# A change to a kernel

A Trainium2 kernel in raw Bass. Each change is traced through the code before it is run; then its result is given, and at the end why.

## The inputs

The reference program's inputs, by name, type and shape:

~~~text
x: float32 [8, 256, 128]
ctx_1024: float32 [8, 64, 128]
L0_attn_W_Q: float32 [16, 64, 128]
L0_attn_W_K: float32 [16, 64, 128]
L0_attn_W_V: float32 [16, 64, 128]
L0_attn_W_O: float32 [16, 128, 64]
L0_xattn_Wq: float32 [128, 128]
L0_xattn_bq: float32 [128]
L0_xattn_Wk: float32 [128, 128]
L0_xattn_bk: float32 [128]
L0_xattn_Wv: float32 [128, 128]
L0_xattn_bv: float32 [128]
L0_xattn_Wo: float32 [128, 128]
L0_xattn_bo: float32 [128]
L0_ffn_router_w: float32 [128, 14]
L0_ffn_rms_w: float32 [14, 128]
L0_ffn_w1: float32 [14, 128, 256]
L0_ffn_w2: float32 [14, 256, 128]
L0_ffn_rms_w_s: float32 [2, 128]
L0_ffn_w1_s: float32 [2, 128, 256]
L0_ffn_w2_s: float32 [2, 256, 128]
L1_attn_W_q: float32 [512, 128]
L1_attn_W_k: float32 [512, 128]
L1_attn_W_v: float32 [128, 128]
L1_attn_W_alpha_w: float32 [512, 128]
L1_attn_W_alpha_b: float32 [512]
L1_attn_W_o: float32 [128, 128]
L1_xattn_Wq: float32 [128, 128]
L1_ffn_router_w: float32 [64, 128]
L1_ffn_e_bias: float32 [64]
L1_ffn_Wg: float32 [64, 128, 64]
L1_ffn_Wu: float32 [64, 128, 64]
L1_ffn_Wd: float32 [64, 64, 128]
L1_ffn_SWg: float32 [128, 128]
L1_ffn_SWu: float32 [128, 128]
L1_ffn_SWd: float32 [128, 128]
~~~

## The kernel

This version passes the check below. Parts that the changes do not touch are left out, as marked.

~~~python
import math
from contextlib import ExitStack
import numpy as np
import concourse.bass as bass
from concourse import mybir
from concourse.alu_op_type import AluOpType as ALU
ACT = mybir.ActivationFunctionType
AX = mybir.AxisListType
F32 = mybir.dt.float32
F32R = mybir.dt.float32r
I32 = mybir.dt.int32
U32 = mybir.dt.uint32
# ... lines 13 to 19 left out
NC_ = N // CH
# ... lines 21 to 25 left out
E1, I1, K1 = 64, 64, 8
# ... lines 27 to 33 left out
def decoder_program(nc, a, out):
# ... lines 35 to 40 left out
    COUNTS_ON = {
# ... lines 42 to 65 left out
        "tok_done": ("halves", 1),
# ... lines 67 to 84 left out
    def sem(name):
        name = COUNTS_ON[name][0] if name in COUNTS_ON else name
        if name not in sems:
            sems[name] = ctx.enter_context(nc.semaphore(name))
        return sems[name]
    def on(name, n):
        return COUNTS_ON[name][1] + n
    def sb(name, shape, dt=F32, scope=ctx):
        return scope.enter_context(nc.sbuf_tensor(name, shape, dt))
    with ctx:
# ... lines 95 to 125 left out
        wql = sb("wql", [128, 128], F32R)
        wrh = sb("wrh", [128, 128], F32R)
        wrl = sb("wrl", [128, 128], F32R)
        wr_in = sb("wr_in", [128, E0R])
        abias = sb("abias", [1, CH])
        abr = sb("abr", [128, CH], F32R)
        onesr = sb("onesr", [128, 128], F32R)
        wo1 = sb("wo1", [128, 128])
        wqe = sb("wqe", [128, 2, 128])
        KK = sb("KK", [128, B * SC])
        vE = sb("vE", [64, B, 128])
        wr1_in = sb("wr1_in", [128, E1])
        wr1h = sb("wr1h", [128, 128], F32R)
        wr1l = sb("wr1l", [128, 128], F32R)
        ebias = sb("ebias", [128, E1])
        wsh = sb("wsh", [128, 384])
# ... lines 142 to 148 stand in the diff
        wd_in = sb("wd_in", [128, 3 * CH + 128], F32, sw)
        wdh = sb("wdh", [128, 3 * CH + 128], F32R, sw)
        wdl = sb("wdl", [128, 3 * CH + 128], F32R, sw)
        pidx = sb("pidx", [128, 2, T], U32, sw)
        gAB = sb("gAB", [128, 2, T], F32, sw)
        keep = sb("keep", [128, 2 * T * 128], F32, sw)
        eqP = keep[:, :].rearrange("p (s t r) -> p s t r", s=2, t=T)
        R = H1 * S
        r0b = [keep[:, n * R:n * R + R] for n in range(2)]
        sa = ExitStack()
        Mh = sb("Mh", [128, H0 * 128], F32R, sa)
        Ml = sb("Ml", [128, H0 * 128], F32R, sa)
        NVh = sb("NVh", [128, H0 * 128], F32R, sa)
        NVl = sb("NVl", [128, H0 * 128], F32R, sa)
        xall = sb("xall", [128, (B + 1) * S], F32, sa)
        xh = [sb(f"xh{k}", [128, S], F32R, sa) for k in range(2)]
# ... lines 165 to 285 left out
        SCo = sb("SCo", [128, T, E1], F32, sf)
        SF = sb("SF", [128, T, E1], F32, sf)
        h1 = sb("h1", [128, T * 8, 4], F32, sf)
        l1 = sb("l1", [128, T * 8, 4], F32, sf)
        h2 = sb("h2", [128, T * 8, 2], F32, sf)
        l2 = sb("l2", [128, T * 8, 2], F32, sf)
        t2 = sb("t2", [128, T * 8, 2], F32, sf)
        h3 = sb("h3", [128, T * 8, 1], F32, sf)
        l3 = sb("l3", [128, T * 8, 1], F32, sf)
        t3 = sb("t3", [128, T * 8, 1], F32, sf)
        GS = sb("GS", [128, T, 12], F32, sf)
        F8 = sb("F8", [128, T, 8], F32, sf)
        FR = sb("FR", [128, T, 8], F32, sf)
        GR = sb("GR", [128, T, 12], F32, sf)
        gm = sb("gm", [128, T, 8], F32, sf)
        FM = sb("FM", [128, T, E1], F32, sf)
        FRP = sb("FRP", [128, T, E1], F32, sf)
        fs = sb("fs", [128, T], F32, sf)
        fi = sb("fi", [128, T], F32, sf)
        GI1 = sb("GI1", [128, T, 128], F32R, sf)
# ... lines 306 to 311 left out
        FU = sb("FU", [128, 2, CH], F32, sf)
        SG16 = sb("SG16", [128, 16, CH], F32, sf)
        U4 = sb("U4", [128, 4, CH], F32, sf)
        FH = sb("FH", [128, 4, CH], F32, sf)
        FHH = sb("FHH", [128, 4, CH], F32R, sf)
        FHL = sb("FHL", [128, 4, CH], F32R, sf)
        OT1 = U4[:, :, :].rearrange("p a c -> p (a c)")
        GW = [GI1[:, :, :].rearrange("p t d -> p (t d)").bitcast(F32), sb("GW", [128, N], F32, sf)]
        sf.close()
        SG = [SG16[:, k, :] for k in range(16)]
        SF2 = SF[:, :, :].rearrange("p t e -> p (t e)")
        UE = ([U4[:, k % 4, :] for k in range(8)] + [GW[1][:, k * CH:k * CH + CH] for k in range(4)]
              + [FU[:, k, :] for k in range(2)] + [SF2[:, k * CH:k * CH + CH] for k in range(2)])
        NEG = -3e38
        SLOT_TOK = bank(7)[:, 256:256 + NT]
        RANK, TOTAL = bank(6)[:, 0:E0R * T], bank(6)[:, 256:256 + E0R * T]
# ... lines 328 to 334 stand in the diff
        xrows = nc.dram_tensor("xrows", (N, 128), F32, kind="Internal").ap()
        yrows = nc.dram_tensor("yrows", (NT * 128, 128), F32, kind="Internal").ap()
        w3s = nc.dram_tensor("w3s", (E1 // 2, 128, 768), F32, kind="Internal").ap()
        block = ctx.enter_context(nc.Block())
        def piece(q):
            r, h = q // 2, q % 2
            return (h * 128, 128) if r == 0 else (256 + h * 256, 256)
        def scores(par, q):
            r, h = q // 2, q % 2
            c = (2 * par + r) * CH + h * (128 if r == 0 else 256)
            return PS[:, c:c + (128 if r == 0 else 256)]
        PTP = bank(4, CH, 2).rearrange("p (a c) -> p a c", a=2)[:, :, 0:384]
        UB, OB = bank(6), bank(7)
        def fold_bank(n):
            return bank(4 + n % 4)
        def bias(n, w):
            return brow[:, n * 128:n * 128 + 128].rearrange("p (o d) -> p o d", o=1).to_broadcast([128, w, 128])
        def cols(start, n):
            return slice(start, start + n) if isinstance(start, int) else ds(start, n)
# ... lines 354 to 362 left out
        def ln_stats(dve, n, c, src=None):
# ... lines 364 to 373 left out
            ln_shift(dve, turn(n, c), slice(4 * c, 4 * c + 4))
# ... lines 375 to 378 left out
        def ln_factors(pool, n, c):
            cc, k = slice(2 * c, 2 * c + 2) if n == 2 else slice(4 * c, 4 * c + 4), turn(n, c)
# ... lines 381 to 396 left out
        def ln_hi(act, n, c):
            act.wait_ge(sem("ln_T"), turn(n, c) + 1)
            act.activation(XTh[:, c * CH:c * CH + CH], ln_bank(n, c), ACT.Copy).then_inc(sem("ln_hi"), 1)
        def ln_lo(dve, n, c):
            dve.wait_ge(sem("ln_hi"), turn(n, c) + 1)
            dve.tensor_tensor(XTl[:, c * CH:c * CH + CH], ln_bank(n, c), XTh[:, c * CH:c * CH + CH].bitcast(F32),
                              ALU.subtract).then_inc(sem("ln_lo"), 1)
# ... lines 404 to 432 left out
        def _(sp):
# ... lines 434 to 444 left out
            for name, dst in (("wd", wd_in), ("abias", abias), ("wo1", wo1), ("wqe", wqe), ("wr1", wr1_in),
                              ("ebias", ebias), ("wsh", wsh)):
                sp.dma_start(dst[tuple([slice(None)] * len(dst.shape))], a[name]).then_inc(sem("l1_in"), 16)
# ... lines 448 to 491 left out
            for g in range(1, B):
# ... lines 493 to 496 left out
                sp.dma_start(Wb[g % 2][:, :].rearrange("p (h t) -> p h t", h=H1),
                             by_batch[g:g + 1, :, :].to_broadcast([128, H1, S])).then_inc(sem(f"decay_in{g % 2}"), 16)
# ... lines 499 to 501 left out
            def gates_in(j, s, half):
                for e in range(2):
                    cc = slice(half * 2 * CH, half * 2 * CH + 2 * CH)
                    sp.dma_start(GW[s][64 * e:64 * e + 64, cc],
                                 coef[cols(j * 2 + e, 1), cc].to_broadcast([64, 2 * CH])).then_inc(sem(f"gates_in{s}{half}"), 16)
# ... lines 507 to 529 left out
            with sp.Fori(2, E1 // 8 - 1) as i:
                for s in range(4):
                    next_gates(i * 4 + s, s, True)
            for s in range(4):
                next_gates(E1 // 2 - 4 + s, s, s < 2)
# ... lines 535 to 537 left out
            for r in range(2):
                sp.wait_ge(sem("last_rows"), on("last_rows", 2 * r + 2))
                tt = slice(T - 4 + 2 * r, T - 2 + 2 * r)
# ... lines 541 to 543 left out
        def _(pool):
# ... lines 545 to 569 left out
            def divide(g, k):
                slot, par = (k - 1) % 4, (k - 1) % 2
                pool.wait_ge(sem("rl_done"), g + 1)
                for r, w in ((0, 128), (1, 256)):
                    v = P[:, slot, 256 * r:256 * r + 2 * w].rearrange("p (h c) -> p h c", h=2)
                    f = rl[:, par, 2 * r:2 * r + 2].rearrange("p (h o) -> p h o", o=1).to_broadcast([128, 2, w])
                    last = pool.tensor_tensor(v, v, f, ALU.mult)
                last.then_inc(sem("norm_done"), 1)
            def split(i, m, raw, w):
                pool.wait_ge(sem(f"split_out{m % 2}"), i * SPLITS // 2 * 16 + m // 2 * 16)
                pool.tensor_tensor(WS[m % 2][:, 0:w], raw, ones[:, 0:1].to_broadcast([128, w]), ALU.mult).then_inc(sem("w_rounded"), 1)
            def split_rest(i, m, raw, w):
                pool.wait_ge(sem("w_rounded"), i * SPLITS + m + 1)
                pool.tensor_tensor(WS[m % 2][:, w:2 * w], raw, WS[m % 2][:, 0:w].bitcast(F32), ALU.subtract).then_inc(sem("split_done"), 1)
            def split_step(i, k):
# ... lines 585 to 592 left out
                elif r == 2:
                    pool.wait_ge(sem(f"split_out{m % 2}"), i * SPLITS // 2 * 16 + m // 2 * 16)
                    pool.tensor_tensor(WS[m % 2][:, 0:HID].bitcast(F32), WR[m % 2][:, 0:HID],
                                       rw[:, cols(i * 4 + q, 1)].to_broadcast([128, HID]), ALU.mult).then_inc(sem("w_rounded"), 1)
# ... lines 597 to 622 left out
            for c in range(NC_):
                cc = slice(c * CH, c * CH + CH)
                pool.wait_ge(sem("q_elu"), 2 * c + 2)
                pool.tensor_tensor(SQ[:, cc], Q[:, cc], Q[:, cc], ALU.mult).then_inc(sem("q_sq"), 1)
            for c in range(NC_):
                cc = slice(4 * c, 4 * c + 4)
# ... lines 629 to 638 left out
            pool.tensor_copy(iotaR[:, :, :], iota128[:, :].rearrange("p (r o) -> p r o", o=1).to_broadcast([128, 128, T])).then_inc(sem("route_consts"), 1)
# ... lines 640 to 647 left out
            def rows_back(b):
                for s, y in enumerate((GA, GB)):
# ... lines 650 to 664 left out
            for b in range(4):
                pool.tensor_copy(dsel[b][:, :, :], sel32[:, 8 * b:8 * b + 8].rearrange("p (h o) -> p h o", o=1)
                                 .to_broadcast([64, H1, 128])).then_inc(sem("dsel_done"), 1)
# ... lines 668 to 672 left out
                    ln_factors(pool, 3, (g - 5) // 2)
                d, f, r0 = dfb[g % 2], gb[g % 2], r0b[g % 2]
                for h in range(2):
                    pool.wait_ge(sem("sgn_done"), 2 * g + h + 1)
                    pool.wait_ge(sem("abs_done"), 2 * g + h + 1)
                    pool.tensor_tensor(later(f, h), later(f, h), later(d, h), ALU.mult).then_inc(sem("signed_done"), 1)
                for h in range(2) if g < B - 1 else (1,):
                    pool.wait_ge(sem("signed_done"), 2 * g + h + 3)
                    pool.tensor_tensor(later(f, h), later(f, h), later(r0, h), ALU.add).then_inc(sem("floor_done"), 1)
            for c in (2, 3):
                ln_factors(pool, 3, c)
            for h in range(2):
                tt = slice(8 * h, 8 * h + 8)
                pool.wait_ge(sem("es_step"), 10 + 2 * h)
                pool.tensor_tensor(SE[:, tt, :], SE[:, tt, :], el[:, tt].rearrange("p (t o) -> p t o", o=1).to_broadcast([128, 8, SC]),
                                   ALU.mult).then_inc(sem("e_prob"), 1)
# ... lines 689 to 695 stand in the diff
            pool.memset(scratch[:, 22:23], 0.0).then_inc(sem("fhh_done"), 1)
            pool.memset(scratch[:, 23:24], 0.0).then_inc(sem("fhl_done"), 2)
# ... lines 698 to 704 stand in the diff
                pool.tensor_tensor(SG[k], SG[k], UE[k], ALU.mult).then_inc(sem("f_early"), 1)
# ... lines 706 to 716 stand in the diff
                    pool.wait_ge(sem("sh_down"), on("sh_down", c - 1))
                pool.tensor_tensor(FHL[:, c % 2, :], FH[:, c % 2, :], FHH[:, c % 2, :].bitcast(F32), ALU.subtract).then_inc(sem("sh_hl"), 1)
            early_product(0)
            early_product(1)
            shared_rest(0)
            early_product(2)
            early_product(3)
# ... lines 724 to 753 stand in the diff
                act.activation(dst, fold_bank(n), ACT.Copy, scale=1.0 if n < 4 else -1.0 / math.sqrt(DH)).then_inc(sem("fold_hi"), 1)
            for n in range(4):
                fold_high(n)
            act.wait_ge(sem("ctx_dve"), CTX_DVE["ck_biased"])
            act.activation(ce[:, :, :], ck[:, :, :], ACT.Exp).then_inc(sem("ctx_act"), 1)
            act.activation(wqh[:, :], wx[:, 3, :], ACT.Copy).then_inc(sem("ctx_act"), 1)
            for n in range(4, 8):
                fold_high(n)
            def split_x(b, slot):
                act.activation(xh[slot][:, :], xall[:, ds(b * S, S)] if not isinstance(b, int) else xall[:, b * S:b * S + S],
                               ACT.Copy).then_inc(sem("xh_done"), 1)
            act.wait_ge(sem("xT_in"), 16)
            act.wait_ge(sem("consts"), 8)
            split_x(0, 0)
            act.wait_ge(sem("ctx_pool"), CTX_POOL["kn_done"])
            act.wait_ge(sem("ctx_pe"), CTX_PE["g2_ready"])
            for b in range(B):
                src = bank(2 + b % 2)[:, b // 2 * 128:b // 2 * 128 + 128]
                act.activation(G2[:, b, :], src, ACT.Copy, scale=kn[:, b:b + 1]).then_inc(sem("ctx_act"), 1)
# ... lines 773 to 780 left out
            with act.Fori(0, B // 2) as i:
                for k in range(STEPS):
                    g = i * STEPS + k
                    act.wait_ge(sem("u_ready"), g + 1)
                    act.activation(Uh[:, :], UB, ACT.Copy).then_inc(sem("u_hi"), 1)
# ... lines 786 to 788 left out
                    act.activation(VO[:, t, 4 * q4:4 * q4 + 4, :], UB, ACT.Copy).then_inc(sem("vo_done"), 1)
# ... lines 790 to 803 left out
            act.activation(kTe[:, :], bank(0), ACT.Copy).then_inc(sem("ctx_act"), 1)
            act.wait_ge(sem("ctx_pe"), CTX_PE["ve_ready"])
            act.activation(vE[:, :, :], bank(1, CH, 2)[0:64, :].rearrange("p (b d) -> p b d", b=B), ACT.Copy).then_inc(sem("ctx_act"), 1)
            act.wait_ge(sem("ctx_pe"), CTX_PE["kk_ready"])
            act.activation(KK[:, :], bank(3), ACT.Copy, scale=1.0 / math.sqrt(D)).then_inc(sem("ctx_act"), 1)
# ... lines 809 to 812 left out
            def scaled_T(c):
                act.wait_ge(sem("ln_T"), NC_ + c + 1)
                act.activation(XTs[:, c * CH:c * CH + CH], bank(c), ACT.Copy).then_inc(sem("ln_hi"), 1)
# ... lines 816 to 824 left out
            def shared_sum(c):
                act.wait_ge(sem("down_done"), 4 * c + 4 if c >= 2 else 8)
                act.activation(OT[:, c * CH:c * CH + CH], bank(c), ACT.Copy).then_inc(sem("sums_out"), 1)
# ... lines 828 to 843 left out
            def slot_out(j):
# ... lines 845 to 847 left out
                act.activation(Y[j % RING][:, :], slot_y, ACT.Copy).then_inc(sem("yt_done"), 1)
# ... lines 849 to 866 left out
            def pair_hi(b):
                act.wait_ge(sem("ln_T"), turn(2, b) + 1)
                act.activation(XTh[:, b * S:b * S + S], XT2, ACT.Copy).then_inc(sem("ln_hi"), 1)
            def query_and_decay(t):
# ... lines 871 to 879 left out
                act.activation(QS[:, p, :], QB, ACT.Copy, scale=1.0 / math.sqrt(64)).then_inc(sem("qs_done"), 1)
# ... lines 881 to 885 left out
            def decay_in(q, src):
                act.wait_ge(sem("ab_T"), q + 1)
                act.activation(AB[:, :, :], src[0:32, :].rearrange("p (n t) -> p n t", n=2), ACT.Copy).then_inc(sem("ab_in"), 1)
# ... lines 889 to 893 left out
            def decay_high(q):
                act.wait_ge(sem("wu_ready"), q + 1)
                act.activation(WUr[q][0:32, :, :], wu[q][:, :, :], ACT.Copy).then_inc(sem("wu_hi"), 1)
            def first_weights(h):
                act.wait_ge(sem("w_bc"), h + 1)
                act.activation(half(Wb[0], h), FW, ACT.Copy).then_inc(sem("w0_out"), 1)
# ... lines 900 to 921 left out
            def state_out(b):
                act.wait_ge(sem("y1_done"), b + 1)
                act.activation(X[:, 2 * b:2 * b + 2, :], y_bank(b).rearrange("p (t d) -> p t d", t=2), ACT.Copy).then_inc(sem("y_out"), 1)
# ... lines 925 to 946 left out
            def rows_T(c):
                act.wait_ge(sem("ln_T"), turn(3, c) + 1)
                act.activation(XTf[:, c * CH:c * CH + CH], ln_bank(3, c), ACT.Copy).then_inc(sem("ln_hi"), 1)
# ... lines 950 to 959 left out
            for c in range(NC_):
                act.wait_ge(sem("e_pe"), c + 1)
                act.activation(PE_T[:, c * CH:c * CH + CH], bank(c)[0:64, :], ACT.Copy).then_inc(sem("e_act"), 1)
            act.preload_act_table(ACT.Sigmoid)
            in_turn(lambda c: ln_norm(act, 4, c), lambda c: ln_hi(act, 4, c), 1)
            for c in range(NC_):
                act.wait_ge(sem("router_T"), c + 1)
                act.activation(FL[:, c * CH:c * CH + CH], bank(4 + c)[0:64, :], ACT.Copy).then_inc(sem("router_out"), 1)
                if c % 2:
                    h = c // 2
                    act.wait_ge(sem("logits_T"), NC_ + h + 1)
                    act.activation(SCo[:, 8 * h:8 * h + 8, :], bank(4 + h).rearrange("p (t e) -> p t e", e=E1),
                                   ACT.Sigmoid).then_inc(sem("f_exp"), 1)
            def early_out(k):
                act.wait_ge(sem("g_ready"), k + 1)
                act.activation(SG[k], bank(4), ACT.Silu).then_inc(sem("fg_done"), 1)
                act.wait_ge(sem("fu_ready"), k + 1)
# ... lines 977 to 985 stand in the diff
                act.activation(FG[:, c % 2, :], bank(6), ACT.Silu).then_inc(sem("sh_sg"), 1)
                for k in EARLY[c]:
                    early_out(k)
                act.wait_ge(sem("sh_h"), on("sh_h", c + 1))
# ... lines 990 to 998 stand in the diff
            def coef_out(c):
                act.wait_ge(sem("gates_T"), NC_ + c + 1)
                act.activation(FL[:, c * CH:c * CH + CH], bank(4 + c % 2 * 2)[0:64, :], ACT.Copy).then_inc(sem("coef_T"), 1)
            def round_f(U, k):
                act.wait_ge(sem("fh_done"), U + 1)
                act.activation(FHH[:, (k - 1) % 4, :], FH[:, (k - 1) % 4, :], ACT.Copy).then_inc(sem("fhh_done"), 1)
            act.wait_ge(sem("sh_down"), on("sh_down", NC_))
            for k in range(1, 16):
                if k in (2, 3, 4, 5):
                    coef_out(k - 2)
                round_f(k, k % 8)
                if k in EARLY_LATE:
                    early_out(EARLY_LATE[k])
            with act.Fori(2, E1 // 4) as i:
                for k in range(8):
                    U = i * 8 + k
# ... lines 1015 to 1018 left out
            def final_sum(c):
                act.wait_ge(sem("fdown_done"), E1 * 2 + 7 + c)
                act.activation(OT1[:, c * CH:c * CH + CH], bank(c), ACT.Copy).then_inc(sem("sums_out"), 1)
            final_sum(0)
            final_sum(1)
            round_f(E1 * 2, 0)
# ... lines 1025 to 1029 left out
        def _(dve):
# ... lines 1031 to 1033 left out
            dve.tensor_reduce(halfones[:, :], ident[:, :].rearrange("p (a c) -> p a c", a=2), AX.X, ALU.add).then_inc(sem("halves"), 1)
            by_head = lambda n: bank(n).rearrange("p (a d) -> p a d", a=4)
            def fold_rest(n):
                dve.wait_ge(sem("fold_hi"), n + 1)
                cols = slice(n % 4 * CH, n % 4 * CH + CH)
                hi, lo = (NVh, NVl) if n < 4 else (Mh, Ml)
                dve.scalar_tensor_tensor(lo[:, cols], fold_bank(n), 1.0 if n < 4 else -1.0 / math.sqrt(DH),
                                         hi[:, cols].bitcast(F32), ALU.mult, ALU.subtract).then_inc(sem("fold_lo"), 1)
# ... lines 1042 to 1056 left out
            dve.tensor_tensor(GBT[:, :, :], bank(0, CH, 2).rearrange("p (b d) -> p b d", b=B),
                              blockones[:, :].rearrange("p (o d) -> p o d", o=1).to_broadcast([128, B, 128]),
                              ALU.mult).then_inc(sem("ctx_dve"), 1)
            def split_x(b, slot):
                dve.tensor_tensor(xl[slot][:, :], xall[:, ds(b * S, S)] if not isinstance(b, int) else xall[:, b * S:b * S + S],
                                  xh[slot][:, :].bitcast(F32), ALU.subtract).then_inc(sem("xl_done"), 1)
# ... lines 1063 to 1068 left out
            dve.tensor_tensor(wql[:, :], wx[:, 3, :], wqh[:, :].bitcast(F32), ALU.subtract).then_inc(sem("ctx_dve"), 1)
# ... lines 1070 to 1073 left out
            dve.tensor_tensor(wrl[:, 0:E0R], wr_in[:, :], wrh[:, 0:E0R].bitcast(F32), ALU.subtract).then_inc(sem("ctx_dve"), 1)
# ... lines 1075 to 1097 left out
            with dve.Fori(0, B // 2) as i:
                for k in range(STEPS):
# ... lines 1100 to 1102 left out
                    dve.tensor_tensor(Ul[:, :], UB, Uh[:, :].bitcast(F32), ALU.subtract).then_inc(sem("u_lo"), 1)
# ... lines 1104 to 1123 left out
            for c in range(NC_):
                cc = slice(c * CH, c * CH + CH)
# ... lines 1126 to 1136 left out
            dve.tensor_copy(wr1h[:, 0:E1], wr1_in[:, :]).then_inc(sem("wr1"), 1)
# ... lines 1138 to 1141 left out
            dve.tensor_tensor(abr[32:33, :], abias[:, :], abr[0:1, :].bitcast(F32), ALU.subtract).then_inc(sem("l1_split"), 1)
            dve.tensor_tensor(wr1l[:, 0:E1], wr1_in[:, :], wr1h[:, 0:E1].bitcast(F32), ALU.subtract).then_inc(sem("l1_split"), 1)
            dve.tensor_tensor(wdl[:, :], wd_in[:, :], wdh[:, :].bitcast(F32), ALU.subtract).then_inc(sem("l1_split"), 1)
            dve.tensor_scalar(wo1e[:, :], wo1[:, :], EPS / 2, None, ALU.mult)
            dve.tensor_tensor(wshl[:, :], wsh[:, :], wshh[:, :].bitcast(F32), ALU.subtract).then_inc(sem("l1_split"), 1)
            for c in range(NC_):
                cc = slice(c * CH, c * CH + CH)
# ... lines 1149 to 1175 left out
            by_tile = lambda x: x.rearrange("p e t -> p t e")
            bt = lambda v, w: v.rearrange("p (t o) -> p t o", o=1).to_broadcast([128, T, w])
            be = lambda v: v.rearrange("p (e o) -> p e o", o=1).to_broadcast([128, E0R, T])
            def choose(c):
                cc = slice(4 * c, 4 * c + 4)
# ... lines 1181 to 1193 left out
                dve.tensor_scalar(by_tile(chosen[:, :, cc]), RP[:, cc, 0:E0R], 2.9e38, None, ALU.is_ge).then_inc(sem("chosen_done"), 1)
# ... lines 1195 to 1197 left out
            def gates_step(n):
                if n == 0:
                    done(dve.tensor_tensor(Lg[:, :, :], G20[:, :, 0:E0R], M8[:, :, 0:1].to_broadcast([128, T, E0R]), ALU.subtract))
# ... lines 1201 to 1213 left out
                elif n == 5:
                    after_last()
                    done(dve.tensor_tensor(Lg[:, :, :], Lg[:, :, :], by_tile(chosen[:, :, :]), ALU.mult))
# ... lines 1217 to 1228 left out
                else:
                    s, n = (n - 10) // 3, (n - 10) % 3
                    after_last()
                    if n == 0:
                        done(dve.tensor_tensor(eqE[:, :, :], by_tile((posA, posB)[s][:, :, :]), bt(pext[:, s, :], E0R), ALU.is_equal))
# ... lines 1234 to 1243 left out
            done(dve.tensor_tensor(over[:, :, :], upto[:, :, T - 1:T].to_broadcast([128, E0R, T]),
                                   iotaK[:, :].rearrange("p (o t) -> p o t", o=1).to_broadcast([128, E0R, T]), ALU.is_gt))
# ... lines 1246 to 1251 left out
            done(dve.tensor_tensor(stile[:, :], ctile[:, :], ntile[:, :], ALU.subtract))
# ... lines 1253 to 1258 left out
            done(dve.tensor_reduce(pext[:, 0, :], by_tile(posA[:, :, :]), AX.X, ALU.min))
            done(dve.scalar_tensor_tensor(posB[:, :, :], chosen[:, :, :], FAR, pos[:, :, :], ALU.mult, ALU.add))
            after_last()
            done(dve.tensor_reduce(pext[:, 1, :], by_tile(posB[:, :, :]), AX.X, ALU.max))
# ... lines 1263 to 1273 left out
            across = lambda x, w: x.rearrange("p (o t) -> p o t", o=1).to_broadcast([128, w, x.shape[-1]])
# ... lines 1275 to 1278 left out
            for s in range(2):
# ... lines 1280 to 1284 left out
                for h in range(2):
                    tt = slice(8 * h, 8 * h + 8)
                    dve.tensor_tensor(eqH[:, s, :, tt], iotaR[:, :, tt], across(rslot16[:, s, tt], 128), ALU.is_equal).then_inc(sem("hot_done"), 1)
            done(dve.tensor_tensor(cmpJ[:, :, :], iotaJ[:, :].rearrange("p (j o) -> p j o", o=1).to_broadcast([128, NT, E0R]),
                                   ctile[:, :].rearrange("p (o e) -> p o e", o=1).to_broadcast([128, NT, E0R]), ALU.is_ge))
# ... lines 1290 to 1327 left out
            def pair_stats(b):
                if b:
                    dve.wait_ge(sem("y_sum"), b)
                else:
                    dve.wait_ge(sem("ya_in0"), on("ya_in0", 64))
                    for s, y in enumerate((GA, GB)):
# ... lines 1334 to 1344 left out
                ln_shift(dve, turn(2, b), slice(2 * b, 2 * b + 2))
            def pair_lo(b):
                bb = slice(b * S, b * S + S)
                dve.wait_ge(sem("ln_hi"), turn(2, b) + 1)
                dve.tensor_tensor(XTl[:, bb], XT2, XTh[:, bb].bitcast(F32), ALU.subtract).then_inc(sem("ln_lo"), 1)
            def signed_values(b):
# ... lines 1351 to 1353 left out
                dve.scalar_tensor_tensor(VP[:, b * S:b * S + S], XT2, EPS, VS[:, :], ALU.subtract, ALU.add).then_inc(sem("vp_done"), 1)
# ... lines 1355 to 1364 left out
            def log_decays(q):
# ... lines 1366 to 1371 left out
                dve.tensor_tensor(relu, logs[:, :, 0, :], relu, ALU.subtract).then_inc(sem("log_sum"), 1)
            def decay_levels(q):
# ... lines 1374 to 1380 left out
                dve.tensor_tensor(e[:, 1, :], bv, mb[:, 1:], ALU.subtract)
                dve.wait_ge(sem("r_step"), 5 * q + 2)
                dve.tensor_tensor(e[:, 0, :], e[:, 0, :], mb[:, 1:], ALU.subtract).then_inc(sem("ea_arg"), 1)
            def decay_weights(q):
# ... lines 1385 to 1391 left out
                dve.tensor_tensor(wu[q][:, :, :], e, rd[:, :].rearrange("p (o t) -> p o t", o=1).to_broadcast([32, 2, S]),
                                  ALU.mult).then_inc(sem("wu_ready"), 1)
            def decay_low(q):
                dve.wait_ge(sem("wu_hi"), q + 1)
                dve.tensor_tensor(WUr[q][32:64, :, :], wu[q][:, :, :], WUr[q][0:32, :, :].bitcast(F32), ALU.subtract).then_inc(sem("wu_done"), 1)
# ... lines 1397 to 1424 left out
            def state_scan(g):
                for h in range(2):
                    dve.wait_ge(sem("u_bc"), 2 * g + h + 1)
                    v = VP[:, g * S:g * S + S].rearrange("p (o t) -> p o t", o=1).to_broadcast([128, 4, S])
# ... lines 1429 to 1459 left out
            def state_stats(b):
# ... lines 1461 to 1466 left out
                if b % 2:
                    last.then_inc(sem("ln_ag"), 1)
                    ln_shift(dve, turn(3, b // 2), slice(2 * b - 2, 2 * b + 2))
# ... lines 1470 to 1501 left out
            def masked_scores(h):
# ... lines 1503 to 1505 left out
                dve.tensor_tensor(sev[:, :, 0, :], sc_[:, :, 0, :], cmask[:, 128:192].rearrange("p (o s) -> p o s", o=1)
                                  .to_broadcast([128, B // 2, SC]), ALU.subtract).then_inc(sem("es_step"), 1)
                dve.tensor_copy(sev[:, :, 1, :], sc_[:, :, 1, :]).then_inc(sem("es_step"), 1)
            def row_reduce(h, after, op):
                tt = slice(8 * h, 8 * h + 8)
                dve.wait_ge(sem("es_step"), after)
                dve.tensor_reduce(em[:, tt], SE[:, tt, :], AX.X, op).then_inc(sem("es_step"), 1)
            def less_maximum(h, after):
                tt = slice(8 * h, 8 * h + 8)
                dve.wait_ge(sem("es_step"), after)
                dve.tensor_tensor(SE[:, tt, :], SE[:, tt, :], em[:, tt].rearrange("p (t o) -> p t o", o=1).to_broadcast([128, 8, SC]),
                                  ALU.subtract).then_inc(sem("es_step"), 1)
# ... lines 1518 to 1523 left out
            row_reduce(0, 2, ALU.max)
            last_norm()
            masked_scores(1)
            less_maximum(0, 3)
            row_reduce(1, 5, ALU.max)
            less_maximum(1, 7)
            for h in range(2):
                dve.wait_ge(sem("e_act"), h + 1)
                row_reduce(h, 8 + 2 * h, ALU.add)
                dve.wait_ge(sem("es_step"), 9 + 2 * h)
                dve.reciprocal(el[:, 8 * h:8 * h + 8], em[:, 8 * h:8 * h + 8]).then_inc(sem("es_step"), 1)
            for c in range(NC_):
                dve.wait_ge(sem("e_pe"), NC_ + c + 1)
                add_bank(c, 4 + c)
                dve.wait_ge(sem("x_added"), NC_ + c + 1)
                ln_stats(dve, 4, c)
            for c in range(NC_):
# ... lines 1541 to 1553 stand in the diff
                    count[0] += 1
                    last_step[h] = count[0]
            def by_tile(op):
                return lambda tt: [op(t) for t in range(tt.start, tt.stop)][-1]
            def shared_hidden(c):
                dve.wait_ge(sem("sh_u"), on("sh_u", c + 1))
                dve.wait_ge(sem("sh_sg"), on("sh_sg", c + 1))
                if c >= 2:
                    dve.wait_ge(sem("sh_hl"), on("sh_hl", c - 1))
                    dve.wait_ge(sem("sh_hh"), on("sh_hh", c - 1))
                dve.tensor_tensor(FH[:, c % 2, :], FG[:, c % 2, :], bank(7), ALU.mult).then_inc(sem("sh_h"), 1)
            gr = lambda x, tt: x[:, 8 * tt.start:8 * tt.stop, :]
# ... lines 1566 to 1597 stand in the diff
                                  ALU.subtract).then_inc(sem("fhl_done"), 1)
            dve.wait_ge(sem("sh_hl"), on("sh_hl", NC_))
            dve.wait_ge(sem("sh_hh"), on("sh_hh", NC_))
            dve.wait_ge(sem("sh_down"), on("sh_down", NC_))
            for k in range(16):
                dve.wait_ge(sem("f_early"), k + 1)
                dve.wait_ge(sem("fgb_ready"), k + 1)
                dve.tensor_tensor(FH[:, k % 4, :], SG[k], bank(GATE_BANKS[k % 2]), ALU.mult).then_inc(sem("fh_done"), 1)
                if k:
                    rest_f(k, k)
            with dve.Fori(2, E1 // 4) as i:
                for k in range(8):
                    U = i * 8 + k
                    dve.wait_ge(sem("fg_done"), U + 3)
                    dve.wait_ge(sem("fu_ready"), U + 1)
                    dve.tensor_tensor(FU[:, k % 2, :], FG[:, k % 2, :], bank(6 + k % 2), ALU.mult).then_inc(sem("ft_done"), 1)
                    rest_f(U, k)
# ... lines 1615 to 1618 left out
            rest_f(E1 * 2, 0)
# ... lines 1620 to 1626 left out
        def _(pe):
# ... lines 1628 to 1631 left out
            def fold(n):
# ... lines 1633 to 1636 left out
                for h in range(4):
                    for m in range(2):
                        rows, p = slice(m * 64, m * 64 + 64), n % 4 // 2 * 4 + h
# ... lines 1640 to 1653 left out
            pe.wait_ge(sem("halves"), 1)
# ... lines 1655 to 1660 left out
            for b in range(B):
                r = slice(b % 2 * 64, b % 2 * 64 + 64)
# ... lines 1663 to 1671 left out
            def project_u(g, k):
                b, p = k // PAIRS, k % PAIRS
                for h in range(2):
                    w = slice((2 * p + h) * 128, (2 * p + h) * 128 + 128)
                    last = mm3(UB[:, h * S:h * S + S], (Mh[:, w], Ml[:, w]), (xh[b][:, :], xl[b][:, :]))
                last.then_inc(sem("u_ready"), 1)
            def transposes(g, k):
# ... lines 1679 to 1681 left out
                for h in range(2):
                    for j, c in enumerate((h * 128, 256 + h * 256, 384 + h * 256)):
# ... lines 1684 to 1725 left out
            def project_query(c):
                cc = slice(c * CH, c * CH + CH)
# ... lines 1728 to 1869 left out
            def pair_sum(b):
# ... lines 1871 to 1876 left out
                for t in pair(b):
                    for s, y in enumerate((GA, GB)):
# ... lines 1879 to 1887 left out
            def values(b):
                bb, w = slice(b * S, b * S + S), slice(3 * CH, 3 * CH + 128)
                pe.wait_ge(sem("ln_lo"), NC_ + b + 1)
                mm3(XT2, (wdh[:, w], wdl[:, w]), (XTh[:, bb], XTl[:, bb])).then_inc(sem("dv_ready"), 1)
            def token_products(t):
                p, tok_cols = t % 2, slice(t * 128, t * 128 + 128)
                for n, dst, what, free, lag in ((2, bank(6 + p), "dz_ready", "z_pos", 2), (0, QB, "dq_ready", "qs_done", 1), (1, bank(2 + p), "dk_ready", "pr_done", 2)):
                    if t >= lag:
                        pe.wait_ge(sem(free), t - lag + 1)
                    w = slice(n * CH, n * CH + CH)
# ... lines 1898 to 2070 left out
            def router_logits(c):
                cc = slice(c * CH, c * CH + CH)
                pe.wait_ge(sem("ln_lo"), NC_ + B + c + 1)
                mm3(bank(4 + c), (wr1h[:, :], wr1l[:, :]), (XTh[:, cc], XTl[:, cc])).then_inc(sem("router_T"), 1)
            def logits_by_token(h):
                pe.wait_ge(sem("router_out"), 2 * h + 2)
                for t in range(8 * h, 8 * h + 8):
                    last = pe.transpose(bank(4 + h)[:, t % 8 * E1:t % 8 * E1 + E1], FL[:, t * 128:t * 128 + 128], ident[0:64, 0:64])
# ... lines 2079 to 2086 left out
            def shared_down(c):
                pe.wait_ge(sem("sh_hl"), on("sh_hl", c + 1))
                mm3(bank(c), (wshh[:, 256:384], wshl[:, 256:384]), (FHH[:, c % 2, :], FHL[:, c % 2, :]),
                    start=False, skip=True).then_inc(sem("sh_down"), 1)
# ... lines 2091 to 2096 left out
            def early_unit(k):
                if k % 4 == 0:
                    pe.wait_ge(sem(f"w3_in{k // 4}"), 16)
                pe.wait_ge(sem("f_exp"), 2)
                pe.wait_ge(sem("fg_done"), k + 2)
                mm3(bank(4), *gate_product(k)).then_inc(sem("g_ready"), 1)
                pe.wait_ge(sem("ft_done"), k + 2)
                mm3(bank(5 if k < 14 else 6), *up_product(k)).then_inc(sem("fu_ready"), 1)
            for c in range(NC_):
                cc = slice(c * CH, c * CH + CH)
                if c:
                    pe.wait_ge(sem("sh_sg"), on("sh_sg", c))
                mm3(bank(6), (wshh[:, 0:128], wshl[:, 0:128]), (XTh[:, cc], XTl[:, cc])).then_inc(sem("sh_g"), 1)
                if c:
                    pe.wait_ge(sem("sh_h"), on("sh_h", c))
                mm3(bank(7), (wshh[:, 128:256], wshl[:, 128:256]), (XTh[:, cc], XTl[:, cc])).then_inc(sem("sh_u"), 1)
                for k in EARLY[c]:
# ... lines 2114 to 2120 stand in the diff
                pe.wait_ge(sem("gates_split"), 1 + t // 8)
# ... lines 2122 to 2127 stand in the diff
                for t in tiles(c):
                    last = pe.transpose(bank(4 + c % 2 * 2)[0:64, t % 4 * 128:t % 4 * 128 + 128], FM[:, t, :], ident[:, :])
                last.then_inc(sem("gates_T"), 1)
            def f_down(U, k):
                s, c = (k - 3) // 4 % 4, (k - 3) % 4
                pe.wait_ge(sem("fhl_done"), U)
                mm3(bank(c), (W3h[s][:, 256:384], W3l[s][:, 256:384]), (FHH[:, (k - 3) % 4, :], FHL[:, (k - 3) % 4, :]),
                    start=False, skip=True).then_inc(sem("fdown_done"), 1)
            def gate_weights(k):
                s, c = k // 4, k % 4
                if k < 4:
                    pe.wait_ge(sem("gates_out"), k + 1)
                if k >= 2:
                    pe.wait_ge(sem("fh_done"), k)
                pe.matmul(bank(GATE_BANKS[k % 2]), fsel[s][:, :, :].rearrange("p e i -> p (e i)"), SELT1[:, c * CH:c * CH + CH],
                          start=True, stop=True).then_inc(sem("fgb_ready"), 1)
            pe.wait_ge(sem("f_sel"), 4)
            for k in range(16):
                gate_weights(k)
                if k == 1:
                    pe.wait_ge(sem("gates_out"), NC_)
                    pe.wait_ge(sem("f_step"), F_STEPS)
# ... lines 2150 to 2169 left out
            with pe.Fori(1, E1 // 8) as i:
# ... lines 2171 to 2177 left out
            f_down(E1 * 2, 0)
            f_down(E1 * 2 + 1, 1)
            pe.wait_ge(sem("fg_done"), E1 * 2 + 2)
            pe.wait_ge(sem("ft_done"), E1 * 2 + 2)
            final_T(0)
            final_T(1)
            f_down(E1 * 2 + 2, 2)
            final_T(2)
            final_T(3)
def host_layout(v):
# ... lines 2188 to 2193 left out
    return {k: f(m) for k, m in {
# ... lines 2195 to 2205 left out
        "wr1": v["L1_ffn_router_w"].T, "ebias": np.broadcast_to(v["L1_ffn_e_bias"][None], (128, E1)),
        "wsh": np.concatenate([v["L1_ffn_S" + n] for n in ("Wg", "Wu", "Wd")], axis=1),
        "w3": np.concatenate([v["L1_ffn_" + n].reshape(E1 // 2, 2, D, I1).transpose(0, 2, 1, 3).reshape(E1 // 2, D, 128)
                              for n in ("Wg", "Wu")] + [v["L1_ffn_Wd"].reshape(E1 // 2, 128, D)], axis=2),
# ... lines 2210 to 2221 left out
~~~

## The check

Each version is built for the chip and then run in the instruction-level simulator with its race detector on. The run must end, and the outputs must be finite and agree with the reference within bounds. A version can fail by a data race, a semaphore race, a deadlock, NaN or inf, wrong values, a read of memory that it has not written, or a refusal by the build. The simulator fills memory that was never written with NaN and refuses most reads of bytes that still belong to an earlier tile.

## Change 1, to the kernel above

~~~diff
--- before.py
+++ after.py
@@ -142,7 +142,6 @@
         wshh = sb("wshh", [128, 384], F32R)
         wshl = sb("wshl", [128, 384], F32R)
         tiny = sb("tiny", [128, 1])
-        zero = sb("zero", [128, 1])
         wo1e = sb("wo1e", [128, 128])
         less_half = sb("less_half", [128, 128])
         sw = ExitStack()
@@ -328,7 +327,7 @@
         EARLY = ((0, 1, 2, 3), (4, 5, 6, 7), (8, 9, 10, 11), (12, 13))
         EARLY_LATE = {7: 14, 9: 15}
         GATE_BANKS = (5, 7, 4, 6)
-        F_STEPS, F_GROUPS = 34, 19
+        F_STEPS, F_MASKED = 40, 24
         decay = nc.dram_tensor("decay", (B * H1, S), F32, kind="Internal").ap()
         coef = nc.dram_tensor("coef", (E1, N), F32, kind="Internal").ap()
         w12f = nc.dram_tensor("w12f", (E0, 128, 2 * HID), F32, kind="Internal").ap()
@@ -689,7 +688,6 @@
             for c in range(NC_):
                 ln_factors(pool, 4, c)
             pool.wait_ge(sem("x_added"), NC_ + NC_)
-            pool.memset(zero[:, :], 0.0).then_inc(sem("f_init"), 1)
             pool.memset(GS[:, :, :], NEG).then_inc(sem("f_init"), 1)
             pool.memset(FR[:, :, :], NEG).then_inc(sem("f_init"), 1)
             pool.memset(scratch[:, 21:22], 0.0).then_inc(sem("fh_done"), 1)
@@ -698,7 +696,7 @@
             pool.memset(scratch[:, 1:2], 0.0).then_inc(sem("fg_done"), 2)
             pool.memset(scratch[:, 2:3], 0.0).then_inc(sem("ft_done"), 2)
             pool.memset(scratch[:, 3:4], 0.0).then_inc(sem("fdown_done"), 10)
-            pool.wait_ge(sem("f_init"), 3)
+            pool.wait_ge(sem("f_init"), 2)
             def early_product(k):
                 pool.wait_ge(sem("fg_done"), k + 3)
                 pool.wait_ge(sem("ft_done"), k + 3)
@@ -706,11 +704,6 @@
             for s in range(4):
                 pool.tensor_copy(fsel[s][:, :, :], sel2[:, s * 2:s * 2 + 2].rearrange("p (e o) -> p e o", o=1)
                                  .to_broadcast([128, 2, 64])).then_inc(sem("f_sel"), 1)
-            halves = (slice(0, 8), slice(8, 16))
-            for h, tt in enumerate(halves):
-                pool.wait_ge(sem("f_exp"), h + 1)
-                pool.tensor_tensor(SF[:, tt, :], SCo[:, tt, :], ebias[:, :].rearrange("p (o e) -> p o e", o=1)
-                                   .to_broadcast([128, 8, E1]), ALU.add).then_inc(sem("f_pool"), 1)
             def shared_rest(c):
                 pool.wait_ge(sem("sh_hh"), on("sh_hh", c + 1))
                 if c >= 2:
@@ -724,30 +717,18 @@
             shared_rest(1)
             early_product(4)
             early_product(5)
-            for h, tt in enumerate(halves):
-                pool.wait_ge(sem("f_step"), F_GROUPS + h)
-                g8 = lambda x: x[:, tt, :].rearrange("p t (g e) -> p (t g) e", e=8)
-                pool.tensor_tensor(g8(FM), g8(SF), gm[:, tt, :].rearrange("p t (g o) -> p (t g) o", o=1)
-                                   .to_broadcast([128, 64, 8]), ALU.mult).then_inc(sem("f_mask"), 1)
-                pool.wait_ge(sem("f_mask"), h + 1)
-                pool.tensor_tensor(FM[:, tt, :], FM[:, tt, :], zero[:, 0:1].rearrange("p (t o) -> p t o", o=1)
-                                   .to_broadcast([128, 8, E1]), ALU.add).then_inc(sem("f_pool"), 1)
             for k in range(6, 10):
                 early_product(k)
             shared_rest(2)
             early_product(10)
             shared_rest(3)
             early_product(11)
-            for h, tt in enumerate(halves):
-                pool.wait_ge(sem("f_hi"), h + 1)
-                pool.tensor_tensor(GI1[:, tt, 64:128], FM[:, tt, :], GI1[:, tt, 0:64].bitcast(F32), ALU.subtract).then_inc(sem("gates_split"), 1)
             for k in range(12, 16):
                 early_product(k)
             for c in range(NC_):
                 ln_factors(pool, 5, c)
         @block.scalar
         def _(act):
-            act.preload_act_table_set("natural_log_exp_and_others")
             def fold_high(n):
                 act.wait_ge(sem("fold"), n + 1)
                 dst = (NVh if n < 4 else Mh)[:, n % 4 * CH:n % 4 * CH + CH]
@@ -977,9 +958,15 @@
                 if 4 <= k < 8:
                     act.wait_ge(sem("f_early"), k - 3)
                 if k >= 14:
-                    act.wait_ge(sem("f_pool"), 4)
+                    act.wait_ge(sem("f_step"), F_MASKED)
                 act.activation(UE[k], bank(5 if k < 14 else 6), ACT.Copy).then_inc(sem("ft_done"), 1)
-            for c in range(NC_):
+            def gates_high(h):
+                act.wait_ge(sem("f_step"), F_STEPS - 1 + h)
+                act.activation(GI1[:, 8 * h:8 * h + 8, 0:64], FM[:, 8 * h:8 * h + 8, :], ACT.Copy).then_inc(sem("f_hi"), 1)
+            for c in range(NC_):
+                if c == NC_ - 1:
+                    gates_high(0)
+                    gates_high(1)
                 act.wait_ge(sem("sh_g"), on("sh_g", c + 1))
                 if c >= 2:
                     act.wait_ge(sem("sh_h"), on("sh_h", c - 1))
@@ -990,9 +977,6 @@
                 if c >= 2:
                     act.wait_ge(sem("sh_down"), on("sh_down", c - 1))
                 act.activation(FHH[:, c % 2, :], FH[:, c % 2, :], ACT.Copy).then_inc(sem("sh_hh"), 1)
-            for h in range(2):
-                act.wait_ge(sem("f_step"), F_STEPS - 1 + h)
-                act.activation(GI1[:, 8 * h:8 * h + 8, 0:64], FM[:, 8 * h:8 * h + 8, :], ACT.Copy).then_inc(sem("f_hi"), 1)
             for c in range(NC_):
                 act.wait_ge(sem("gates_T"), c + 1)
                 act.activation(SELT1[:, c * CH:c * CH + CH], bank(GATE_BANKS[c]), ACT.Copy).then_inc(sem("gates_out"), 1)
@@ -1541,13 +1525,13 @@
                 ln_lo(dve, 4, c)
             count = [0]
             last_step = [0, 0]
-            dve.wait_ge(sem("f_init"), 3)
-            def step(ops, pool_steps=0):
-                for h in range(2):
-                    if pool_steps:
-                        dve.wait_ge(sem("f_pool"), pool_steps + h)
+            dve.wait_ge(sem("f_init"), 2)
+            def step(ops, halves=(0, 1)):
+                for h in halves:
+                    if last_step[h]:
+                        dve.wait_ge(sem("f_step"), last_step[h])
                     else:
-                        dve.wait_ge(sem("f_step"), last_step[h])
+                        dve.wait_ge(sem("f_exp"), h + 1)
                     tt = slice(8 * h, 8 * h + 8)
                     last = [op(tt) for op in ops][-1]
                     last.then_inc(sem("f_step"), 1)
@@ -1566,32 +1550,42 @@
             g8 = lambda x, tt: x[:, tt, :].rearrange("p t (g e) -> p (t g) e", e=8)
             tg = lambda x, tt: gr(x, tt).rearrange("p (t g) o -> p t (g o)", g=8)
             b8 = lambda v, w: v.rearrange("p (t o) -> p t o", o=1).to_broadcast([128, 8, w])
+            for h in range(2):
+                step([lambda tt: dve.tensor_tensor(SF[:, tt, :], SCo[:, tt, :], ebias[:, :].rearrange("p (o e) -> p o e", o=1)
+                                                   .to_broadcast([128, 8, E1]), ALU.add)], (h,))
+                step([lambda tt: dve.tensor_tensor(gr(h1, tt), g8(SF, tt)[:, :, 0:4], g8(SF, tt)[:, :, 4:8], ALU.max),
+                      lambda tt: dve.tensor_tensor(gr(l1, tt), g8(SF, tt)[:, :, 0:4], g8(SF, tt)[:, :, 4:8], ALU.min)], (h,))
+                step([lambda tt: dve.tensor_tensor(gr(h2, tt), gr(h1, tt)[:, :, 0:2], gr(h1, tt)[:, :, 2:4], ALU.max),
+                      lambda tt: dve.tensor_tensor(gr(t2, tt), gr(h1, tt)[:, :, 0:2], gr(h1, tt)[:, :, 2:4], ALU.min),
+                      lambda tt: dve.tensor_tensor(gr(l2, tt), gr(l1, tt)[:, :, 0:2], gr(l1, tt)[:, :, 2:4], ALU.max)], (h,))
+                step([lambda tt: dve.tensor_tensor(gr(l2, tt), gr(l2, tt), gr(t2, tt), ALU.max)], (h,))
+                step([lambda tt: dve.tensor_tensor(gr(h3, tt), gr(h2, tt)[:, :, 0:1], gr(h2, tt)[:, :, 1:2], ALU.max),
+                      lambda tt: dve.tensor_tensor(gr(t3, tt), gr(h2, tt)[:, :, 0:1], gr(h2, tt)[:, :, 1:2], ALU.min),
+                      lambda tt: dve.tensor_tensor(gr(l3, tt), gr(l2, tt)[:, :, 0:1], gr(l2, tt)[:, :, 1:2], ALU.max)], (h,))
+                step([lambda tt: dve.tensor_tensor(gr(l3, tt), gr(l3, tt), gr(t3, tt), ALU.max)], (h,))
+                step([lambda tt: dve.tensor_tensor(GS[:, tt, 0:8], tg(h3, tt), tg(l3, tt), ALU.add)], (h,))
             shared_hidden(0)
-            step([lambda tt: dve.tensor_tensor(gr(h1, tt), g8(SF, tt)[:, :, 0:4], g8(SF, tt)[:, :, 4:8], ALU.max),
-                  lambda tt: dve.tensor_tensor(gr(l1, tt), g8(SF, tt)[:, :, 0:4], g8(SF, tt)[:, :, 4:8], ALU.min)], pool_steps=1)
-            step([lambda tt: dve.tensor_tensor(gr(h2, tt), gr(h1, tt)[:, :, 0:2], gr(h1, tt)[:, :, 2:4], ALU.max),
-                  lambda tt: dve.tensor_tensor(gr(t2, tt), gr(h1, tt)[:, :, 0:2], gr(h1, tt)[:, :, 2:4], ALU.min),
-                  lambda tt: dve.tensor_tensor(gr(l2, tt), gr(l1, tt)[:, :, 0:2], gr(l1, tt)[:, :, 2:4], ALU.max)])
-            step([lambda tt: dve.tensor_tensor(gr(l2, tt), gr(l2, tt), gr(t2, tt), ALU.max)])
-            step([lambda tt: dve.tensor_tensor(gr(h3, tt), gr(h2, tt)[:, :, 0:1], gr(h2, tt)[:, :, 1:2], ALU.max),
-                  lambda tt: dve.tensor_tensor(gr(t3, tt), gr(h2, tt)[:, :, 0:1], gr(h2, tt)[:, :, 1:2], ALU.min),
-                  lambda tt: dve.tensor_tensor(gr(l3, tt), gr(l2, tt)[:, :, 0:1], gr(l2, tt)[:, :, 1:2], ALU.max)])
-            step([lambda tt: dve.tensor_tensor(gr(l3, tt), gr(l3, tt), gr(t3, tt), ALU.max)])
-            step([lambda tt: dve.tensor_tensor(GS[:, tt, 0:8], tg(h3, tt), tg(l3, tt), ALU.add)])
             step([by_tile(lambda t: dve.max(F8[:, t, :], GS[:, t, 0:8]))])
-            shared_hidden(1)
             step([lambda tt: dve.tensor_copy(FR[:, tt, 0:4], F8[:, tt, 0:4])])
             step([by_tile(lambda t: dve.match_replace(GR[:, t, :], FR[:, t, :], GS[:, t, :], -NEG))])
             step([lambda tt: dve.tensor_scalar(gm[:, tt, :], GR[:, tt, 0:8], 2.9e38, None, ALU.is_ge)])
-            shared_hidden(2)
-            step([by_tile(lambda t: dve.max(F8[:, t, :], FM[:, t, :]))], pool_steps=3)
+            step([lambda tt: dve.tensor_tensor(g8(FM, tt), g8(SF, tt), gm[:, tt, :].rearrange("p t (g o) -> p (t g) o", o=1)
+                                               .to_broadcast([128, 64, 8]), ALU.mult)])
+            step([lambda tt: dve.tensor_scalar(FM[:, tt, :], FM[:, tt, :], 0.0, None, ALU.add)])
+            step([by_tile(lambda t: dve.max(F8[:, t, :], FM[:, t, :]))])
             step([by_tile(lambda t: dve.match_replace(FRP[:, t, :], F8[:, t, :], FM[:, t, :], NEG))])
-            shared_hidden(3)
+            shared_hidden(1)
             step([lambda tt: dve.scalar_tensor_tensor(FM[:, tt, :], FRP[:, tt, :], -2.9e38, SCo[:, tt, :], ALU.is_le, ALU.mult)])
             step([lambda tt: dve.tensor_reduce(fs[:, tt], FM[:, tt, :], AX.X, ALU.add)])
             step([lambda tt: dve.tensor_scalar(fs[:, tt], fs[:, tt], 0.4, 0.4e-20, ALU.mult, ALU.add)])
             step([lambda tt: dve.reciprocal(fi[:, tt], fs[:, tt])])
             step([lambda tt: dve.tensor_tensor(FM[:, tt, :], FM[:, tt, :], b8(fi[:, tt], E1), ALU.mult)])
+            shared_hidden(2)
+            for h in range(2):
+                tt = slice(8 * h, 8 * h + 8)
+                dve.wait_ge(sem("f_hi"), h + 1)
+                dve.tensor_tensor(GI1[:, tt, 64:128], FM[:, tt, :], GI1[:, tt, 0:64].bitcast(F32), ALU.subtract).then_inc(sem("gates_split"), 1)
+            shared_hidden(3)
             def rest_f(U, k):
                 dve.wait_ge(sem("fhh_done"), U + 1)
                 dve.tensor_tensor(FHL[:, (k - 1) % 4, :], FH[:, (k - 1) % 4, :], FHH[:, (k - 1) % 4, :].bitcast(F32),
@@ -2114,7 +2108,6 @@
                     early_unit(k)
                 if c:
                     shared_down(c - 1)
-            shared_down(NC_ - 1)
             pe.wait_ge(sem("sh_h"), on("sh_h", NC_))
             pe.wait_ge(sem("ft_done"), 14 + 2)
             for t in range(T):
@@ -2122,6 +2115,7 @@
                 last = pe.transpose(bank(GATE_BANKS[t // 4])[:, t % 4 * 128:t % 4 * 128 + 128], GI1[:, t, :].bitcast(F32), ident[:, :])
                 if t % 4 == 3:
                     last.then_inc(sem("gates_T"), 1)
+            shared_down(NC_ - 1)
             def coef_back(c):
                 if c >= 2:
                     pe.wait_ge(sem("coef_T"), c - 1)
~~~

### Trace

1. Hunks in order.
 - Tile `zero` [128,1] goes, with its memset.
 - `F_STEPS, F_GROUPS = 34, 19` becomes `F_STEPS, F_MASKED = 40, 24`.
 - `f_init` waits drop from 3 to 2 on Pool and Vector.
 - Pool loses the `SF` bias add, the `FM` mask and +0 add, and the `GI1` low half (`f_pool`, `f_mask`, `gates_split`).
 - Scalar loses `preload_act_table_set`. `early_out` for k>=14 waits `f_step` 24. The `GI1` high half moves ahead of the c=3 trip.
 - Vector's `step` takes `halves` and first waits `f_exp`. It gains the bias add, mask, +0 add and `gates_split`. `shared_hidden` calls move.
 - TensorE's `shared_down(NC_ - 1)` moves behind the gate transposes.

2. Does `f_init` still reach its count? Pool increments at the memsets of `GS` and `FR`: 2. Both printed waits ask 2. Closed. No printed line still reads `zero`.

3. Step count. The per-half loop has 7 calls per half: bias, h1/l1, h2/t2/l2, l2, h3/t3/l3, l3, GS. h=0 takes 1..7 and h=1 takes 8..14. The two-half calls follow: F8 15,16; FR 17,18; GR 19,20; gm 21,22; mask 23,24; +0 25,26; F8 27,28; FRP 29,30; scores 31,32; reduce 33,34; scale 35,36; reciprocal 37,38; product 39,40. `gates_high(h)` waits 39 and 40, the two final `FM` writes. TensorE's `wait_ge(sem("f_step"), F_STEPS)` asks 40. All agree.

4. `UE[14]` and `UE[15]` are the two CH-wide pieces of `SF2`. Can `early_out(14)` overwrite `SF` while it is read? The last `SF` readers are the two mask ops, steps 23 and 24, and the wait is 24. Later steps read `FM`, `F8`, `FRP`, `SCo`, `fs`, `fi`. Closed.

5. Dependencies inside `step`. For h=0, `last_step[0]` is 0, so the first call waits `f_exp` 1, fired by the Sigmoid write of `SCo[:, 0:8]`. The second waits `f_step` 1, the seventh waits 6. For h=1 the first waits `f_exp` 2, the next 8, the last 13. Call F8 then waits 7 for h=0 and 14 for h=1. The Trainium skill (VectorE, the DRAIN) says a same-engine read-after-write needs a semaphore; every consumer here waits on its producer's own count or a later one of its half. Within a multi-op step the ops write different tiles and read earlier steps' results, and the increment rides on the last op of a FIFO engine. `gr` slices are rows 0:64 and 64:128, so the halves are disjoint.

6. Who orders `ebias` for Vector, now that Vector reads it? The SP loop sends wd, abias, wo1, wqe, wr1, ebias, wsh, each adding 16 to `l1_in`. Vector already reads `wsh` in the `wshl` subtraction, and `wsh` is the last of those seven. The exact wait is in left-out lines. A sound wait for `wsh` on this shared semaphore has to be the full count, which also covers `ebias`; the trace rests on that.

7. First writes in the sf region. `SF` and `FM` were first written by Pool and are now first written by Vector. Vector waits `f_init` 2, which Pool raises after `x_added` 8 and its own earlier work, and it waits `f_exp` before `SF`. Vector already wrote neighbours `h1`, `l1` there. `GI1` is written by Scalar earlier than before, but only after `f_step` 40. TensorE at that time reads `XTh`, `XTl`, `wshh`, `wshl`, `FHH`, `FHL` and the unit weights, all still live rather than remains of an older scope. No printed line shows a late reader under `GI1`.

8. Deadlock, trip by trip.
 - c=0: Vector does 14 steps needing only `f_exp` 2, which Scalar raises before its loop; then `shared_hidden(0)` needs `sh_u` 1 and `sh_sg` 1. TensorE issues both products before early units. Scalar finishes `early_out` 0..3, meets `sh_h` 1, raises `sh_hh` 1.
 - c=1: TensorE waits `sh_sg` 1, then `sh_h` 1. Scalar gives `sh_sg` 2; `early_out` 4..7 need `f_early` 1..4. Pool's order is products 0,1, rest(0), products 2,3, so these come from trip 0 data. Scalar then waits `sh_h` 2; Vector reaches `shared_hidden(1)` after step 30 and no step between needs Scalar.
 - c=2: Scalar gives `sh_sg` 3, runs 8..11, waits `sh_h` 3. Vector runs steps 31..40 first, then `shared_hidden(2)`, needing `sh_u` 3, `sh_sg` 3, `sh_hl` 1 and `sh_hh` 1. All exist.
 - c=3: Scalar does `gates_high` on 39 and 40, already raised ahead of `sh_h` 3. Vector's `f_hi` waits 1 and 2 are met, then `shared_hidden(3)` needs `sh_sg` 4, which follows `gates_high` and `sh_g` 4. TensorE issues `sh_g` 4 after `sh_sg` 3. Early units 12,13 need `fg_done` 14 and 15, from `early_out` 11 and 12. No cycle.

9. Moved `shared_down(3)`. The transposes wait `sh_h` 4, `ft_done` 16 and `gates_split` 1 or 2, none fed by `sh_down` 4. Vector's `gates_split` precedes `shared_hidden(3)`. Scalar's last `FHH` copy waits `sh_down` 2, given in TensorE's c=2 trip. Pool's rest(3) also waits `sh_down` 2. After the transposes TensorE waits `sh_hl` 4, from Pool after product 10 and rest(2). Scalar takes `gates_T` before its own `sh_down` wait of 4. It drains.

10. PSUM. Transposes write banks 5,7,4,6. Bank 7's last reader is `shared_hidden(3)`, covered by `sh_h` 4. Bank 6's is the Silu behind `sh_sg` 4, implied by `sh_h` 4. Banks 4 and 5 were read by `early_out(13)`, covered by `ft_done` 16. `shared_down(3)` accumulates in bank 3 only. The has_written bits are cleared per bank, so transposes elsewhere leave bank 3's sum alone.

11. `GI1`: Vector subtracts `GI1[..0:64]` after `f_hi`, from `FM` final since 39/40. TensorE reads tile t at `gates_split` 1+t//8, so t=0..7 need half 0 and t=8..15 half 1. Scalar's high write is ordered through `f_hi`. Closed.

12. Legality and values. The +0 add is a `tensor_scalar` with immediate 0.0 in place, equal to the old add of the zero tile. The mask uses shapes [128,64,8] for both operands. Names `gr`, `g8`, `tg` are defined ahead of the new loop. Dropping the preload changes table timing; the Trainium skill says the back end puts a load before each activation that needs one.

13. `FH`/`FHH`/`FHL` rings of two: c=2 writes wait `sh_hl` 1, `sh_hh` 1 and `sh_down` 1; c=3 waits 2 of each. Unchanged by the move.

14. Forecast: no fault found. The riskiest new access is Vector's read of `ebias`, closed by its existing use of later-loaded `wsh` under the same semaphore. Next is the write of `UE[14]` over `SF`, closed by `F_MASKED` equal to 24. The version should pass.

Verdict before the run: it passes the check (chance of passing: 88 in 100).

### Result

The version passed the check. It also gave the right result on a Trainium2 chip.

## Why change 1 passed

A near version deadlocked:

~~~text
DeadlockException: Deadlock detected!
simulate(): machine quiescent with 13 timeline(s) still parked — deadlock:
  Core 0: ACT waits for DVE, DVE waits for ACT.
  The program has branches, so an instruction said to be still to come may never run.
  Core 0: ACT is stuck at I-2799 (EventSemaphore, just before kernel.py:973): u_lo (Sem222) is 67 and must be >= 68. DVE I-4785 (TensorTensor, kernel.py:1545) would add 1, but comes 4 instructions after I-4778, where DVE is stuck.
[cut]
~~~

From that version to this one:

~~~diff
--- before.py
+++ after.py
@@ -961,5 +961,11 @@
                     act.wait_ge(sem("f_step"), F_MASKED)
                 act.activation(UE[k], bank(5 if k < 14 else 6), ACT.Copy).then_inc(sem("ft_done"), 1)
-            for c in range(NC_):
+            def gates_high(h):
+                act.wait_ge(sem("f_step"), F_STEPS - 1 + h)
+                act.activation(GI1[:, 8 * h:8 * h + 8, 0:64], FM[:, 8 * h:8 * h + 8, :], ACT.Copy).then_inc(sem("f_hi"), 1)
+            for c in range(NC_):
+                if c == NC_ - 1:
+                    gates_high(0)
+                    gates_high(1)
                 act.wait_ge(sem("sh_g"), on("sh_g", c + 1))
                 if c >= 2:
@@ -972,7 +978,4 @@
                     act.wait_ge(sem("sh_down"), on("sh_down", c - 1))
                 act.activation(FHH[:, c % 2, :], FH[:, c % 2, :], ACT.Copy).then_inc(sem("sh_hh"), 1)
-            for h in range(2):
-                act.wait_ge(sem("f_step"), F_STEPS - 1 + h)
-                act.activation(GI1[:, 8 * h:8 * h + 8, 0:64], FM[:, 8 * h:8 * h + 8, :], ACT.Copy).then_inc(sem("f_hi"), 1)
             for c in range(NC_):
                 act.wait_ge(sem("gates_T"), c + 1)
@@ -2106,5 +2109,4 @@
                 if c:
                     shared_down(c - 1)
-            shared_down(NC_ - 1)
             pe.wait_ge(sem("sh_h"), on("sh_h", NC_))
             pe.wait_ge(sem("ft_done"), 14 + 2)
@@ -2114,4 +2116,5 @@
                 if t % 4 == 3:
                     last.then_inc(sem("gates_T"), 1)
+            shared_down(NC_ - 1)
             def coef_back(c):
                 if c >= 2:
~~~

The easiest place to break is the order between Scalar and Vector around the last `shared_hidden`. Vector now waits `dve.wait_ge(sem("f_hi"), h + 1)` for both halves before `shared_hidden(3)`, the fourth increment of `sh_h`. Scalar raises `f_hi` only in `gates_high`. The line `if c == NC_ - 1:` puts both calls ahead of the c=3 wait `act.wait_ge(sem("sh_h"), on("sh_h", c + 1))`. They need only `f_step` 39 and 40, which Vector issues before `shared_hidden(2)`, so nothing closes a loop.

The near version has the two `f_hi` copies after the loop. There Scalar at c=3 waits for `sh_h` 4 while Vector waits for `f_hi`. The message fits: "ACT waits for DVE, DVE waits for ACT", with ACT one short, 67 against 68, and the missing DVE `TensorTensor` I-4785 four instructions after I-4778. The message does not say which wait holds I-4778. It is likely an `f_hi` wait, since the two `f_hi` waits and their subtractions stand directly before `shared_hidden(3)`; how waits are folded into instructions is not printed, so the four does not fix which one. That `sh_h` is counted on `u_lo` is likely, since the mapping is left out. The rule comes from the code and the message: a wait placed before an increment on one in-order queue must not depend on that increment. The later place of `shared_down(NC_ - 1)` does not bear on this cycle.

The trace in hindsight. Step 8 decided it: at c=3 it puts `gates_high` before `sh_h` 4, and Vector's `f_hi` waits are met before `shared_hidden(3)`. The recounts of `f_step` (40, with the mask at 23 and 24) in step 3 hold.

Step 7 is false in "only after `f_step` 40": `F_STEPS - 1 + h` gives 39 for half 0 and 40 for half 1, as step 3 itself has it.

Step 6 rested on the left-out wait for `l1_in`. Step 7 rested on unseen earlier tenants of the `GI1` bytes. The pass settles both for this program. Step 14 ranked `ebias` as riskiest, although the near run shows that the place of `gates_high` was the sharper risk.

To carry over. When a subtraction moves to an engine's queue ahead of an increment that another engine awaits, check that the other engine produces the subtraction's input before it starts that wait; run the last loop trip by hand.
